# A change to a kernel

A Trainium2 kernel in raw Bass. Each change is traced through the code before it is run; then its result is given, and at the end why.

## The inputs

From the reference program:

~~~python
kernel_name = 'mk_decoder_postln_d4_seqx_r8_9e5bbc'
~~~

The reference program's inputs, by name, type and shape:

~~~text
x: float32 [4, 256, 256]
ctx_2048: float32 [4, 256, 256]
itok_BxS_13_99985: int32 [4, 256]
L0_attn_norm_scale: float32 [256]
L0_attn_split_scale: float32 [256]
L0_attn_Wq: float32 [256, 256]
L0_attn_Wk: float32 [128, 256]
L0_attn_Wv: float32 [128, 256]
L0_attn_Wo: float32 [256, 256]
L0_xattn_W_fc: float32 [256, 256]
L0_xattn_b_fc: float32 [256]
L0_xattn_W_q: float32 [256, 256]
L0_xattn_b_q: float32 [256]
L0_xattn_W_k: float32 [256, 256]
L0_xattn_b_k: float32 [256]
L0_xattn_W_v: float32 [256, 256, 1, 1]
L0_xattn_b_v: float32 [256]
L0_ffn_SU_ug: float32 [256]
L0_ffn_SU_dp: float32 [1024]
L0_ffn_Wscale_ug: float32 [2048]
L0_ffn_Wscale_dp: float32 [256]
L0_ffn_W_up: float32 [1024, 256]
L0_ffn_W_gate: float32 [1024, 256]
L0_ffn_W_down: float32 [256, 1024]
L1_attn_Wq: float32 [256, 256]
L1_attn_Wk: float32 [256, 256]
L1_attn_Wv: float32 [256, 256]
L1_attn_Wo: float32 [256, 256]
L1_xattn_Wh: float32 [2, 128, 128]
L1_xattn_wg_w: float32 [256, 256]
L1_xattn_wo_w: float32 [256, 256]
L1_xattn_gn_gamma: float32 [256]
L1_xattn_gn_beta: float32 [256]
L1_ffn_w1: float32 [1024, 256]
L1_ffn_b1: float32 [1024]
L1_ffn_w2: float32 [256, 1024]
L1_ffn_b2: float32 [256]
L2_attn_norm_w: float32 [256]
L2_attn_W_skip: float32 [256, 512]
L2_attn_W_in: float32 [256, 512]
L2_attn_conv_w: float32 [4, 1, 512]
L2_attn_conv_b: float32 [512]
L2_attn_W_delta_1: float32 [512, 128]
L2_attn_W_delta_2: float32 [128, 512]
L2_attn_b_delta_2: float32 [512]
L2_attn_W_B: float32 [512, 16]
L2_attn_W_C: float32 [512, 16]
L2_attn_A_log: float32 [512, 16]
L2_attn_W_D: float32 [512]
L2_attn_W_out: float32 [512, 256]
L2_xattn_Wq: float32 [256, 256]
L2_xattn_bq: float32 [256]
L2_xattn_Wkv: float32 [256, 512]
L2_xattn_bkv: float32 [512]
L2_xattn_Wp: float32 [256, 256]
L2_xattn_bp: float32 [256]
L2_ffn_gate_w: float32 [8, 256]
L2_ffn_w_up: float32 [704, 256]
L2_ffn_w_gate: float32 [704, 256]
L2_ffn_w_down: float32 [256, 704]
L2_ffn_up_A: float32 [8, 16, 256]
L2_ffn_up_B: float32 [8, 704, 16]
L2_ffn_gate_A: float32 [8, 16, 256]
L2_ffn_gate_B: float32 [8, 704, 16]
L2_ffn_down_A: float32 [8, 16, 704]
L2_ffn_down_B: float32 [8, 256, 16]
L3_attn_W_qkv: float32 [256, 768]
L3_attn_b_qkv: float32 [768]
L3_attn_W_out: float32 [256, 256]
L3_attn_b_out: float32 [256]
L3_ffn_gate_weight: float32 [64, 256]
L3_ffn_w_gate: float32 [64, 256, 96]
L3_ffn_w_up: float32 [64, 256, 96]
L3_ffn_w_down: float32 [64, 96, 256]
~~~

## The kernel

This version passes the check below. Parts that the changes do not touch are left out, as marked.

~~~python
from contextlib import ExitStack
import numpy as np
import concourse.bass as bass
from concourse import mybir
from concourse.alu_op_type import AluOpType as ALU
ACT = mybir.ActivationFunctionType
F32 = mybir.dt.float32
BF16 = mybir.dt.bfloat16
I32 = mybir.dt.int32
AX = mybir.AxisListType
P = 128
B, S, D = 4, 256, 256
T = B * S
TILES = T // P
DC = D // P
HALF = 512
HALVES = T // HALF
# ... lines 18 to 119 left out
class Core:
    def __init__(self, nc, ctx):
        self.nc, self.ctx = nc, ctx
# ... lines 123 to 125 left out
    def sem(self, name):
        if name not in self.sems:
            self.sems[name] = self.ctx.enter_context(self.nc.semaphore(name))
            self.base[name] = 0
        return self.sems[name]
# ... lines 131 to 135 left out
    def link(self, eng, name, ins):
        s = self.sem(name)
        self.base[name] += 1
        ins.then_inc(s, 1)
        eng.wait_ge(s, self.base[name])
    def sb(self, ctx, name, shape, dt=F32):
        return ctx.enter_context(self.nc.sbuf_tensor(name, shape, dt))
def attention_rings(k, ctx, label):
    k.probs, k.probsT = k.sb(ctx, label + "_probs", [P, 4, 2, S]), k.sb(ctx, label + "_probsT", [P, 3, 4, P])
def project(k, label, n, products, evacuate, on_sync=None, on_pool=None, on_dve=None, on_act=None,
# ... lines 146 to 149 left out
    filled, by_act, by_dve = k.sem("banks_filled"), k.sem("banks_emptied_by_act"), k.sem("banks_emptied_by_dve")
    f0, a0, d0 = k.at("banks_filled"), k.at("banks_emptied_by_act"), k.at("banks_emptied_by_dve")
    with nc.Block(label) as block:
        @block.tensor
        def _(pe):
            for g in range(n):
                if before is not None:
                    before[0](pe, g)
                if g >= 8:
                    if by_scalar(g - 8):
                        pe.wait_ge(by_act, a0 + acts(g - 8) + 1)
                    else:
                        pe.wait_ge(by_dve, d0 + g - 8 - acts(g - 8) + 1)
                for out, lhsT, rhs, start, stop, turn in products(g, k.bank(g % 8)):
                    last = nc.tensor.matmul(out, lhsT, rhs, start=start, stop=stop, is_transpose=turn,
                                            skip_group_check=True)
                last.then_inc(filled, 1)
        @block.scalar
        def _(act):
            if before is not None:
                before[1](act)
            for g in filter(by_scalar, range(n)):
                act.wait_ge(filled, f0 + g + 1)
                evacuate(g, k.bank(g % 8), nc.scalar, True).then_inc(by_act, 1)
            if on_act is not None:
                on_act(act)
        @block.vector
        def _(dve):
            if before is not None:
                before[2](dve)
            if on_dve is not None:
                on_dve(dve)
            for g in (g for g in range(n) if not by_scalar(g)):
                dve.wait_ge(filled, f0 + g + 1)
                evacuate(g, k.bank(g % 8), nc.vector, False).then_inc(by_dve, 1)
        if on_sync is not None:
            @block.sync
            def _(sp):
                on_sync(sp)
        if on_pool is not None:
            @block.gpsimd
            def _(pool):
                on_pool(pool)
# ... lines 193 to 199 left out
def scaled(nc, on_act, out, in_, scale, bias=None):
# ... lines 201 to 215 left out
        m, half = divmod(g, HALVES)
        cols = slice(half * HALF, (half + 1) * HALF)
# ... lines 218 to 227 left out
        c, half = divmod(g, HALVES)
# ... lines 229 to 232 left out
    m, half = divmod(g, HALVES)
    return m, slice(half * HALF, (half + 1) * HALF)
def layernorm_in(k, label, products, extras=(), times=1.0, out_scale=None, rows=None, eps=1e-5, turned_out=None):
# ... lines 236 to 248 left out
    with nc.Block(label) as block:
        @block.tensor
        def _(pe):
            for i in range(TILES + 3):
                if i < TILES:
                    if i >= 4:
                        pe.wait_ge(sum_taken, m0 + i - 3)
                    for out, lhsT, rhs, start, stop, turn in products(i, k.bank(i % 4)):
                        last = nc.tensor.matmul(out, lhsT, rhs, start=start, stop=stop, is_transpose=turn,
                                                skip_group_check=True)
                    last.then_inc(out_ready, 1)
                if i >= 3:
                    j = i - 3
                    pe.wait_ge(norm_done, n0 + j + 1)
                    if j >= 4:
                        pe.wait_ge(turned_taken, w0 + j - 3)
                    for c in range(DC):
                        last = nc.tensor.transpose(k.bank(4 + j % 4)[:, c * P:(c + 1) * P],
                                                   rows[:, j, c * P:(c + 1) * P], k.identity[:, :])
                    last.then_inc(rows_turned, 1)
        @block.vector
        def _(dve):
            for i in range(TILES + 2):
# ... lines 272 to 275 left out
                if i < TILES:
# ... lines 277 to 284 left out
                    if out_scale is not None:
                        add = nc.vector.scalar_tensor_tensor(r, bank, out_scale(i), src, ALU.mult, ALU.add)
                    elif residual:
                        add = nc.vector.scalar_tensor_tensor(r, src, times, bank, ALU.mult, ALU.add)
                    else:
                        add = nc.vector.tensor_copy(r, bank)
                    add.then_inc(sum_taken, 1)
                if 1 <= i <= TILES:
                    dve.wait_ge(combined, c0 + i)
                    nc.vector.tensor_scalar(var[:, i - 1:i], mv[:, i - 1, 1:2], eps, None, ALU.add).then_inc(var_ready, 1)
# ... lines 295 to 325 left out
        def _(act):
            for i in range(TILES):
                act.wait_ge(rows_turned, t0 + i + 1)
                turned_out(i, k.bank(4 + i % 4)).then_inc(turned_taken, 1)
        if store is not None:
            @block.sync
            def _(sp):
                for i in range(TILES):
                    sp.wait_ge(norm_done, n0 + i + 1)
                    sp.dma_start(store[i], rows[:, i, :]).then_inc(k.sem("stored"), 16)
                sp.wait_ge(k.sem("stored"), 16 * TILES)
# ... lines 337 to 339 left out
def attention(k, label, units, per_row, scores, values, ends, n_act=3, n_of=4, row_banks=1,
# ... lines 341 to 344 left out
    s_ready, mx_ready, exp_done, turned_, by_act, by_dve, added, row_done, row_copied, row_turned = (
        k.sem(s) for s in names)
# ... lines 347 to 356 left out
    with nc.Block(label) as block:
        @block.tensor
        def _(pe):
            def turn_row_back(row):
                pe.wait_ge(row_copied, rc0 + row + 1)
# ... lines 362 to 365 left out
            for i in range(units + 3):
# ... lines 367 to 373 left out
                if 2 <= i < units + 2:
                    u = i - 2
                    pe.wait_ge(exp_done, e0 + u + 1)
                    if u >= 3:
                        if on_act(u - 3):
                            pe.wait_ge(by_act, pa0 + acts(u - 3))
                        else:
                            pe.wait_ge(by_dve, pd0 + u - 2 - acts(u - 3))
# ... lines 382 to 387 left out
                if i >= 3:
# ... lines 389 to 391 left out
                    else:
                        pe.wait_ge(by_dve, pd0 + u + 1 - acts(u))
                    row = u // per_row
                    if u % per_row == 0 and row >= rows_open:
                        pe.wait_ge(row_done, r0 + row - rows_open + 1)
# ... lines 397 to 405 left out
        def _(dve):
            def end_row(row):
                if turn_back is not None:
                    dve.wait_ge(row_turned, rt0 + row + 1)
                if row:
                    dve.wait_ge(row_done, r0 + row)
                ends(dve, row, row_bank(row)).then_inc(row_done, 1)
            for i in range(units + 3):
# ... lines 414 to 420 left out
                if 2 <= i < units + 2 and not on_act(i - 2):
# ... lines 422 to 425 left out
                    nc.vector.tensor_copy(*turned_probs(u)).then_inc(by_dve, 1)
                if i >= 3 and (i - 2) % per_row == 0:
                    row = (i - 3) // per_row
                    dve.wait_ge(added, v0 + (row + 1) * per_row)
                    if turn_back is None:
                        end_row(row)
                    else:
                        if row >= 2:
                            dve.wait_ge(row_turned, rt0 + row - 1)
                        nc.vector.tensor_copy(turn_back[:, row % 2, :], k.bank(row_bank(row))).then_inc(row_copied, 1)
# ... lines 436 to 440 left out
        def _(act):
            for i in range(units + 2):
                if i < units:
                    act.wait_ge(mx_ready, m0 + i + 1)
                    if i >= 4:
                        act.wait_ge(turned_, t0 + i - 3)
                    for h in range(2):
                        n = chunks(i) * P
                        last = nc.scalar.activation(probs[:, i % 4, h, :n], k.bank(i % 3)[:, h * S:h * S + n],
                                                    ACT.Exp, bias=mx[:, i % 4, h:h + 1])
                    last.then_inc(exp_done, 1)
                if i >= 2 and on_act(i - 2):
                    u = i - 2
                    act.wait_ge(turned_, t0 + u + 1)
                    if u >= 3:
                        act.wait_ge(added, v0 + u - 2)
                    nc.scalar.activation(*turned_probs(u), ACT.Copy).then_inc(by_act, 1)
# ... lines 458 to 463 left out
def unit_of(u, pairs):
    row, pair = divmod(u, pairs)
    b, qt = divmod(row, S // P)
    return b, qt, pair
def head_sums_divided(k, heads, hd, out, first=0, slot=None):
# ... lines 469 to 477 left out
        c, cols = half_of(g)
# ... lines 479 to 484 left out
        def _(act):
            for i in range(TILES // 2):
                last = nc.scalar.activation(dst[:, i, :], src[:, i, :], ACT.Square, accum_out=k.ssq[:, i:i + 1])
            last.then_inc(k.sem("half_squared"), 1)
            act.wait_ge(k.sem("factors_ready"), k.at("factors_ready") + 1)
            for i in range(TILES // 2):
                nc.scalar.activation(dst[:, i, :], src[:, i, :], ACT.Copy, scale=k.inv[:, i:i + 1])
        @block.vector
        def _(dve):
            for i in range(TILES // 2, TILES):
                last = nc.vector.tensor_tensor_reduce(
                    out=dst[:, i, :], in0=src[:, i, :], in1=src[:, i, :], scale=1.0, scalar=0.0,
                    op0=ALU.mult, op1=ALU.add, accum_out=k.ssq[:, i:i + 1])
            k.link(dve, "dve_step", last)
            dve.wait_ge(k.sem("half_squared"), k.at("half_squared") + 1)
            finish(dve)
            nc.vector.engine_nop().then_inc(k.sem("factors_ready"), 1)
            for i in range(TILES // 2, TILES):
                nc.vector.tensor_scalar(dst[:, i, :], src[:, i, :], k.inv[:, i:i + 1], None, ALU.mult)
        @block.gpsimd
        def _(pool):
            pool.wait_ge(k.sem("power_base"), k.at("power_base") + 1)
            nc.gpsimd.tensor_tensor(k.powered[:, :], k.inv[:, :], k.powers[:, :], ALU.pow)\
                .then_inc(k.sem("power_done"), 1)
# ... lines 509 to 515 left out
def l0_attn(k, w):
# ... lines 517 to 519 left out
    with ExitStack() as ctx:
# ... lines 521 to 528 left out
        scale = k.sb(ctx, "l0_scale", [P, DC])
# ... lines 530 to 532 left out
            k.link(dve, "dve_step", nc.vector.tensor_tensor(scale[:, :], norm, split, ALU.mult))
            power(k, dve, nc.vector.tensor_scalar(k.inv[:, :], k.ssq[:, :], 1.0 / D, None, ALU.mult))
            k.link(dve, "dve_step", nc.vector.tensor_scalar(k.inv[:, :], k.powered[:, :], 1e-8, None, ALU.add))
# ... lines 536 to 570 left out
        def _(dve):
            steps(dve)
def swiglu(k, label, n, products, out, gate_scale=lambda g: 1.0, up_scale=lambda g: 1.0, first=None, mask=None,
# ... lines 574 to 578 left out
    with nc.Block(label) as block:
        @block.tensor
        def _(pe):
            for g in range(n):
                if g >= 4:
                    pe.wait_ge(gated_ready, d0 + g - 3)
                for out_, lhsT, rhs, start, stop in products(g, k.bank(2 * (g % 4)), k.bank(2 * (g % 4) + 1)):
                    last = nc.tensor.matmul(out_, lhsT, rhs, start=start, stop=stop, skip_group_check=True)
                last.then_inc(ready, 1)
        @block.scalar
        def _(act):
            for g in range(n):
                act.wait_ge(ready, g0 + g + 1)
                if g >= 4:
                    act.wait_ge(gated_ready, d0 + g - 3)
                nc.scalar.activation(k.gated[:, g % 4, :], k.bank(2 * (g % 4)), ACT.Silu,
                                     scale=gate_scale(g)).then_inc(silu_ready, 1)
        @block.vector
        def _(dve):
            if first is not None:
                first(dve)
            for g in range(n):
                dve.wait_ge(silu_ready, s0 + g + 1)
                nc.vector.scalar_tensor_tensor(out(g), k.bank(2 * (g % 4) + 1), up_scale(g), k.gated[:, g % 4, :],
                                               ALU.mult, ALU.mult).then_inc(gated_ready, 1)
                if mask is not None:
                    dve.wait_ge(gated_ready, d0 + g + 1)
                    nc.vector.tensor_tensor(out(g), out(g), mask(g), ALU.mult)
        if on_sync is not None:
            @block.sync
            def _(sp):
                on_sync(sp)
# ... lines 611 to 633 left out
def split_and_stack(k, label, select, sides):
# ... lines 635 to 639 left out
    def cast_parts(act):
        for j in range(count + 1):
            if j < count:
                n, c = pieces[j]
                _, src, parts, _ = sides[n]
                nc.scalar.activation(parts[:, 0, c], src[:, c], ACT.Copy).then_inc(cast, 1)
            if j >= 1:
# ... lines 647 to 649 left out
                nc.scalar.activation(parts[:, 1, c], src[:, c], ACT.Copy).then_inc(cast, 1)
# ... lines 651 to 666 left out
        side, _, parts, _ = sides[n]
# ... lines 668 to 679 left out
def attention16(k, label, ctx, select, q, kk, v1, out, mask=None):
# ... lines 681 to 684 left out
    for half in range(HALVES):
        cols = slice(half * HALF, (half + 1) * HALF)
# ... lines 687 to 689 left out
        def scores(u):
            b, qt, pair = unit_of(u, 8)
# ... lines 692 to 699 left out
        def values(u, bank, pT, half=half):
            b, qt, pair = unit_of(u, 8)
# ... lines 702 to 706 left out
def l0_xattn(k, w):
# ... lines 708 to 710 left out
    with ExitStack() as ctx:
# ... lines 712 to 723 left out
        def steps(pool):
# ... lines 725 to 746 left out
def l0_ffn(k, w):
# ... lines 748 to 751 left out
    with ExitStack() as ctx:
# ... lines 753 to 759 left out
        def steps(dve):
# ... lines 761 to 839 left out
def l1_xattn(k, w):
# ... lines 841 to 844 left out
    with ExitStack() as ctx:
# ... lines 846 to 877 left out
            k.link(dve, "dve_step", nc.vector.tensor_tensor(flat, flat, m, ALU.mult))
            k.link(dve, "dve_step", nc.vector.scalar_tensor_tensor(flat, flat, -1.0, flat, ALU.mult, ALU.max))
# ... lines 880 to 885 left out
        def with_gamma(i, bank):
            for c in range(DC):
                last = nc.scalar.activation(yT[:, c, i * P:(i + 1) * P], bank[:, c * P:(c + 1) * P], ACT.Identity,
                                            scale=gamma[:, c:c + 1], bias=beta[:, c:c + 1])
# ... lines 890 to 896 left out
def quantise_rows(k, label, src, width, weights_mean, qrows, alpha):
# ... lines 898 to 904 left out
    with nc.Block(label) as block:
        @block.scalar
        def _(act):
            for i in range(TILES):
                ins = nc.scalar.activation(k.squares[:, :width], src[:, i, :], ACT.Square, accum_out=k.ssq[:, i:i + 1])
                if i + 1 < TILES:
                    k.link(act, "act_step", ins)
            ins.then_inc(squared, 1)
            for i in filter(by_act, range(TILES)):
                act.wait_ge(added, d0 + i + 1)
                nc.scalar.activation(qrows[:, i, :], k.wide[:, i % 2, :width], ACT.Copy, bias=-ROUND).then_inc(taken, 1)
        @block.vector
        def _(dve):
# ... lines 918 to 923 left out
            k.link(dve, "dve_step", nc.vector.tensor_scalar(s[:, 1, :], k.powered[:, :], width ** -0.5, None, ALU.mult))
            k.link(dve, "dve_step", nc.vector.tensor_tensor(s[:, 2, :], s[:, 0, :], s[:, 1, :], ALU.mult))
            k.link(dve, "dve_step", nc.vector.tensor_scalar(s[:, 2, :], s[:, 2, :], 1e-5, None, ALU.max))
            k.link(dve, "dve_step", nc.vector.reciprocal(s[:, 3, :], s[:, 2, :]))
            k.link(dve, "dve_step", nc.vector.tensor_scalar(s[:, 3, :], s[:, 3, :], 127.0, None, ALU.mult))
            k.link(dve, "dve_step", nc.vector.tensor_tensor(s[:, 3, :], s[:, 3, :], s[:, 1, :], ALU.mult))
            k.link(dve, "dve_step", nc.vector.tensor_scalar(alpha[:, :], s[:, 2, :], weights_mean, 1.0 / 127,
                                                            ALU.mult, ALU.mult))
            for i in range(TILES):
# ... lines 933 to 937 left out
                nc.vector.tensor_scalar(k.wide[:, i % 2, :width], src[:, i, :], s[:, 3, i:i + 1], ROUND,
                                        ALU.mult, ALU.add).then_inc(added, 1)
# ... lines 940 to 944 left out
        def _(pool):
            pool.wait_ge(k.sem("power_base"), k.at("power_base") + 1)
            nc.gpsimd.tensor_tensor(k.powered[:, :], k.inv[:, :], k.powers[:, :], ALU.pow)\
                .then_inc(k.sem("power_done"), 1)
# ... lines 949 to 954 left out
def l1_ffn(k, w):
# ... lines 956 to 958 left out
    with ExitStack() as ctx:
# ... lines 960 to 970 left out
            def _(act):
                nc.scalar.activation(sign1[:, :, :], w1, ACT.Sign)
                nc.scalar.activation(sign2[:, :, :], w2, ACT.Sign)
            @block.vector
            def _(dve):
                for n, wn in enumerate((w1, w2)):
                    nc.vector.tensor_reduce(sums[:, n:n + 1], wn, AX.XY, ALU.add, apply_absolute_value=True)
# ... lines 978 to 990 left out
        def first(g, bank):
# ... lines 992 to 1008 left out
def l3_attn(k, w):
# ... lines 1010 to 1012 left out
    with ExitStack() as ctx:
# ... lines 1014 to 1019 left out
        def steps(pool):
# ... lines 1021 to 1037 left out
        project(k, "l3_q", 4, features_out(wq, k.XT),
                lambda g, bank, eng, on_act: scaled(nc, on_act, qT[:, g // 2, half_of(g)[1]], bank, hd ** -0.5,
                                                    bq4[:, g // 2:g // 2 + 1]), on_pool=v_bias)
# ... lines 1041 to 1043 left out
def l3_xattn(k, w):
    nc, experts, per_expert = k.nc, 4, 12500 // 4
    with ExitStack() as ctx:
        k.gated = k.sb(ctx, "l3x_gated", [P, 4, HALF])
# ... lines 1048 to 1059 left out
                k.link(dve, "dve_step", nc.vector.tensor_tensor(own[:, e, :], own[:, e, :], own[:, e + 1, :],
                                                                ALU.subtract))
# ... lines 1062 to 1070 left out
        swiglu(k, "l3x_swiglu", experts * 4, gate_up, h_out, first=choose,
# ... lines 1072 to 1078 left out
def l2_attn(k, w):
    nc, chunks, states = k.nc, 4, 16
    wsi, wd1, wout = w("wsi", DC), w("wd1", chunks), w("wout", chunks)
    wd2, wbc, conv, alog = w("wd2"), w("wbc", chunks), w("conv", chunks), w("alog", chunks)
    norm, conv_b, bd2, dskip, pick = (w(n) for n in ("norm", "conv_b", "bd2", "dskip", "pick"))
    with ExitStack() as ctx:
        area = [k.sb(ctx, f"l2_area{i}", [P, chunks * T]) for i in range(4)]
        xpad = k.sb(ctx, "l2_xpad", [P, chunks, B, 3 + S])
        xn = area[0][:, :TILES * D].rearrange("p (i d) -> p i d", d=D)
        xnT = area[0][:, TILES * D:].rearrange("p (c t) -> p c t", t=T)
        flat = lambda t: t[:, :].rearrange("p (c t) -> p c t", t=T)
        delta, gate, x, tmp = (flat(a) for a in area)
        dx = tmp
        bc = k.sb(ctx, "l2_bc", [96, T])
        bc3 = k.sb(ctx, "l2_bc3", [96, T], BF16)
# ... lines 1094 to 1100 stand in the diff
            nc.vector.tensor_copy(pick_bf[:, :], pick[0:96, :])
            k.link(dve, "dve_step", nc.vector.memset(k.powers[:, :], -0.5))
            power(k, dve, nc.vector.tensor_scalar(k.inv[:, :], k.ssq[:, :], 1.0 / D, 1e-5, ALU.mult, ALU.add))
            k.link(dve, "dve_step", nc.vector.tensor_copy(k.inv[:, :], k.powered[:, :]))
        rms_rows(k, "l2_rms", k.X, xn, finish)
        project(k, "l2_turned", DC * HALVES, turned(k, xn),
                lambda g, bank, eng, on_act: scaled(nc, on_act, xnT[:, g // 2, half_of(g)[1]], bank,
                                                    norm[:, g // 2:g // 2 + 1]))
        into = lambda first: lambda g, bank: features_out(wsi, xnT)(g + HALVES * first, bank)
        project(k, "l2_in", HALVES * chunks, into(chunks),
                lambda g, bank, eng, on_act: copy(nc, on_act, xpad[:, g // 2, 2 * (g % 2):2 * (g % 2) + 2, 3:],
                                                  bank.rearrange("p (b t) -> p b t", b=2)))
        convolved = k.sem("l2_convolved")
        def convolve(dve):
            for c in range(chunks):
                out = tmp[:, c, :].rearrange("p (b t) -> p b t", b=B)
                k.link(dve, "dve_step", nc.vector.tensor_scalar(out, xpad[:, c, :, 0:S], conv[:, c, 0:1], None,
                                                                ALU.mult))
                for j in range(1, 4):
                    ins = nc.vector.scalar_tensor_tensor(out, xpad[:, c, :, j:j + S], conv[:, c, j:j + 1], out,
                                                         ALU.mult, ALU.add)
# ... lines 1122 to 1128 left out
        project(k, "l2_skip", HALVES * chunks, into(0),
                lambda g, bank, eng, on_act: nc.scalar.activation(gate[:, g // 2, half_of(g)[1]], bank, ACT.Silu),
                on_dve=convolve, on_act=activate)
        def small(g, bank):
            cols = slice(g % 2 * HALF, (g % 2 + 1) * HALF)
# ... lines 1134 to 1137 left out
        def small_out(g, bank, eng, on_act):
            cols = slice(g % 2 * HALF, (g % 2 + 1) * HALF)
            return copy(nc, on_act, d1[:, cols], bank) if g < 2 else copy(nc, on_act, bc[:, cols], bank[:96, :])
        project(k, "l2_delta1_bc", 4, small, small_out)
        def split_bc(dve):
            k.link(dve, "dve_step", nc.vector.tensor_copy(bc3[:, :], bc[:, :]))
            k.link(dve, "dve_step", nc.vector.tensor_tensor(bc[:, :], bc[:, :], bc3[:, :], ALU.subtract))
            nc.vector.tensor_copy(bc3[32:64, :], bc[32:64, :])
            k.link(dve, "dve_step", nc.vector.tensor_copy(bc3[64:96, :], bc[64:96, :]))
            k.link(dve, "dve_step", nc.vector.tensor_tensor(bc[64:96, :], bc[64:96, :], bc3[64:96, :], ALU.subtract))
            nc.vector.tensor_copy(bc3[64:96, :], bc[64:96, :])
        def z_out(g, bank, eng, on_act):
            c, cols = half_of(g)
            nc.scalar.activation(delta[:, c, cols], bank, ACT.Identity, bias=bd2[:, c:c + 1])
            return nc.scalar.activation(tmp[:, c, cols], bank, ACT.Abs, bias=bd2[:, c:c + 1])
        project(k, "l2_delta2", chunks * HALVES,
                lambda g, bank: [(bank, wd2[:, g // 2 * P:(g // 2 + 1) * P], d1[:, half_of(g)[1]], True, True, False)],
                z_out, on_dve=split_bc)
        log_ready, act_step = k.sem("l2_log_ready"), "act_step"
        with nc.Block("l2_softplus") as block:
            @block.scalar
            def _(act):
                nc.scalar.activation(a_neg[:, :, :], alog, ACT.Exp)
                k.link(act, act_step, nc.scalar.activation(tmp, tmp, ACT.Exp, scale=-1.0))
                for c in range(chunks):
                    nc.scalar.activation(tmp[:, c, :], tmp[:, c, :], ACT.Ln, bias=1.0).then_inc(log_ready, 1)
                nc.scalar.activation(a_neg[:, :, :], a_neg[:, :, :], ACT.Copy, scale=-1.0)
            @block.vector
            def _(dve):
                for c in range(chunks):
                    dve.wait_ge(log_ready, c + 1)
# ... lines 1169 to 1279 stand in the diff
                            dve.wait_ge(summed, 2 * i + e + 1)
                            k.link(dve, "dve_step", nc.vector.scalar_tensor_tensor(
                                yT[:, c, :], x[:, c, :], dskip[:, c:c + 1], spread(4 + 2 * e), ALU.mult, ALU.add))
                            nc.vector.tensor_tensor(yT[:, c, :], yT[:, c, :], gate[:, c, :], ALU.mult)\
                                .then_inc(k.sem("l2_gated"), 1)
        layernorm_in(k, "l2_out", rows_out(wout, yT, D, chunks), times=2.0)
def fake_quantised(k, dve, x, groups, size, m, inv, t):
    nc = k.nc
    k.link(dve, "dve_step", nc.vector.tensor_reduce(m, x, AX.X, ALU.max, apply_absolute_value=True))
    k.link(dve, "dve_step", nc.vector.tensor_scalar(m, m, 1.0 / 127, 1e-8, ALU.mult, ALU.max))
    k.link(dve, "dve_step", nc.vector.reciprocal(inv, m))
    k.link(dve, "dve_step", nc.vector.tensor_tensor(x, x, inv.unsqueeze(2).broadcast_to([P, groups, size]), ALU.mult))
    k.link(dve, "dve_step", nc.vector.tensor_scalar(x, x, ROUND, -ROUND, ALU.add, ALU.add))
def l2_xattn(k, w):
# ... lines 1294 to 1298 left out
    with ExitStack() as ctx:
# ... lines 1300 to 1324 left out
        def biases(pool):
            nc.gpsimd.memset(q_stack[:, :, :, :], 0.0)
            nc.gpsimd.memset(k_stack, 0.0)
            for g in range(2 * TILES):
                pool.wait_ge(emptied[g % 2], empty0[g % 2] + g // 2 + 1)
                rows = (q if g < TILES else kk)[:, g % TILES, :]
                nc.gpsimd.tensor_tensor(rows, rows, bq if g < TILES else bk, ALU.add)
        project(k, "l2x_qkv", 20, qkv, qkv_out, on_pool=biases)
# ... lines 1333 to 1337 left out
            def _(dve):
                nc.vector.tensor_copy(f16_id[:, :], k.identity[:, :])
                k.link(dve, "dve_step", nc.vector.tensor_scalar(q[:, :, :], q[:, :, :], hd ** -0.5, None, ALU.mult))
                fake_quantised(k, dve, by_group(q), groups, hd, q_s[:, :], inv[:, :], None)
                nc.vector.engine_nop().then_inc(rounded_q, 1)
                nc.vector.tensor_copy(part(q_stack[:, :, :, :], 0), by_group(q))
                nc.vector.tensor_copy(part(q_stack[:, :, :, :], 1), by_group(q))
            @block.scalar
            def _(act):
                act.wait_ge(rounded_q, 1)
                nc.scalar.activation(part(q_stack[:, :, :, :], 2), by_group(q), ACT.Copy)
# ... lines 1349 to 1355 left out
            k.link(dve, "dve_step", nc.vector.tensor_tensor(
                x, x, k_s[:, :].unsqueeze(2).broadcast_to([P, groups, hd]), ALU.mult))
            for n in range(3):
                k.link(dve, "dve_step", nc.vector.tensor_copy(part(k_stack, n), x))
                if n < 2:
                    k.link(dve, "dve_step", nc.vector.tensor_tensor(x, x, part(k_stack, n), ALU.subtract))
# ... lines 1362 to 1380 left out
        scores, max_, exp, rounded, turned_, by_act, by_dve, added, row_done = (k.sem("l2x_" + n) for n in names)
        on_act = lambda u: u % 4 != 3
        acts = lambda u: sum(on_act(n) for n in range(u + 1))
        with nc.Block("l2x_attention") as block:
            @block.tensor
            def _(pe):
                for i in range(units + 4):
# ... lines 1388 to 1397 left out
                    if 2 <= i < units + 2:
                        u = i - 2
                        pe.wait_ge(rounded, u + 1)
                        if u >= 2:
                            pe.wait_ge(*((by_act, acts(u - 2)) if on_act(u - 2) else (by_dve, u - 1 - acts(u - 2))))
# ... lines 1403 to 1406 left out
                    if i >= 4:
                        u = i - 4
                        tile, h = divmod(u, heads)
                        pe.wait_ge(*((by_act, acts(u)) if on_act(u) else (by_dve, u + 1 - acts(u))))
# ... lines 1411 to 1417 left out
            def _(dve):
                for i in range(units + 4):
# ... lines 1420 to 1424 left out
                        k.link(dve, "dve_step", nc.vector.tensor_reduce(
                            mx[:, i % 4, 0:1], k.psum[:, 2 * (i % 2):2 * (i % 2) + 2, :], AX.XY, ALU.max, negate=True))
                        nc.vector.tensor_scalar(mx[:, i % 4, 1:2], mx[:, i % 4, 0:1], q_s[:, i:i + 1], None,
                                                ALU.mult).then_inc(max_, 1)
                    if 1 <= i <= units:
# ... lines 1430 to 1433 left out
                        nc.vector.tensor_scalar(e16[:, u % 3, :], e[:, u % 3, :], 255.0, 1024.0,
                                                ALU.mult, ALU.add).then_inc(rounded, 1)
                    if 2 <= i < units + 2 and not on_act(i - 2):
# ... lines 1437 to 1440 left out
                        nc.vector.tensor_scalar(pT[:, u % 3, :, :], k.bank(4 + u % 2).bitcast(F16)
                                                .rearrange("p (c t) -> p c t", c=TILES), -1024.0, None,
                                                ALU.add).then_inc(by_dve, 1)
                    if i >= 4 and (i - 3) % heads == 0:
# ... lines 1445 to 1448 left out
                        k.link(dve, "dve_step", nc.vector.reciprocal(k.recip[:, :], sums[:, tile % 2, :]))
                        k.link(dve, "dve_step", nc.vector.tensor_scalar(k.recip[:, :], k.recip[:, :], 1.0 / 255, None,
                                                                        ALU.mult))
                        nc.vector.tensor_tensor(
                            o[:, tile, :].rearrange("p (h d) -> p h d", h=heads),
                            k.bank(6 + tile % 2)[:, :D].rearrange("p (h d) -> p h d", h=heads),
                            k.recip[:, :].unsqueeze(2).broadcast_to([P, heads, hd]), ALU.mult).then_inc(row_done, 1)
# ... lines 1456 to 1481 left out
def l2_ffn(k, w):
# ... lines 1483 to 1489 left out
    with ExitStack() as ctx:
# ... lines 1491 to 1520 left out
        pair = lambda step: (4, 0, 2)[step % 3]
        first_pair, second_pair = lambda u: pair(2 * u), lambda u: pair(2 * u + 1)
        with nc.Block("l2f_experts") as block:
# ... lines 1524 to 1610 left out
            def _(dve):
# ... lines 1612 to 1620 left out
                k.link(dve, "dve_step", nc.vector.tensor_copy(index_f[:, :, :], index[:, :, :]))
# ... lines 1622 to 1645 left out
                def mask_down(half):
# ... lines 1647 to 1649 left out
                    k.link(dve, "dve_step", nc.vector.scalar_tensor_tensor(
                        down[:, cols], k.bank(7), 2.0, mask[:, 1, cols], ALU.mult, ALU.mult))
                    nc.vector.tensor_tensor(down[:, cols], down[:, cols], part[:, :], ALU.add).then_inc(down_masked, 1)
                for i in range(units + 1):
# ... lines 1654 to 1660 left out
                    if i >= 1:
# ... lines 1662 to 1669 left out
                        nc.vector.tensor_tensor(t_up[:rows, ring, :], k.bank(second_pair(u))[:rows, :],
                                                base[:rows, ring, 0, :], ALU.add).then_inc(up_added, 1)
                        dve.wait_ge(gate_copied, u + 1)
                        nc.vector.tensor_tensor(t_gate[:rows, ring, :], k.bank(second_pair(u) + 1)[:rows, :],
                                                base[:rows, ring, 1, :], ALU.add).then_inc(gate_added, 1)
# ... lines 1675 to 1694 left out
            def _(pool):
                for u in range(units):
                    m, rows, ring = u % chunks, rows_of[u % chunks], u % 2
                    pool.wait_ge(first_weighed, u + 1)
                    pool.wait_ge(second_weighed, u + 1)
                    nc.gpsimd.tensor_tensor(mixed[:rows, m, half_cols(u)], ch[:rows, 0, ring, :],
                                            ch[:rows, 1, ring, :], ALU.add).then_inc(mixed_added, 1)
            @block.scalar
            def _(act):
                for g in range(4):
                    act.wait_ge(low_filled, g + 1)
                    nc.scalar.activation(low[:, g // 2, g % 2 * HALF:(g % 2 + 1) * HALF], k.bank(g),
                                         ACT.Copy).then_inc(low_copied, 1)
                act.wait_ge(base_filled, 1)
                nc.scalar.activation(base[:, 0, 0, :], k.bank(first_pair(0)), ACT.Copy).then_inc(up_copied, 1)
# ... lines 1710 to 1713 left out
                for n in range(4):
                    nc.scalar.activation(mask[:, n // 2, n % 2 * HALF:(n % 2 + 1) * HALF], k.bank(n),
                                         ACT.Copy).then_inc(masks_copied, 1)
                act.wait_ge(shares_filled, 1)
                for n in range(4):
                    nc.scalar.activation(share[:, n // 2, n % 2 * HALF:(n % 2 + 1) * HALF], k.bank(n),
                                         ACT.Copy).then_inc(shares_copied, 1)
                for i in range(1, units + 1):
                    if i < units:
# ... lines 1723 to 1726 left out
                        nc.scalar.activation(base[:rows, i % 2, 0, :], k.bank(first_pair(i))[:rows, :],
                                             ACT.Copy).then_inc(up_copied, 1)
# ... lines 1729 to 1745 left out
def l3_ffn(k, w):
# ... lines 1747 to 1749 left out
    with ExitStack() as ctx:
# ... lines 1751 to 1772 left out
        spread = lambda t: t.unsqueeze(2).broadcast_to([P, TILES, experts])
        with nc.Block("l3f_route") as block:
            @block.vector
            def _(dve):
                nc.vector.memset(zeros[:, :], 0.0)
                k.link(dve, "dve_step", nc.vector.tensor_reduce(mx[:, :], p[:, :, :], AX.X, ALU.max))
                nc.vector.tensor_tensor(p[:, :, :], p[:, :, :], spread(mx[:, :]), ALU.subtract).then_inc(max_ready, 1)
                dve.wait_ge(exp_ready, 1)
                k.link(dve, "dve_step", nc.vector.tensor_reduce(total[:, :], p[:, :, :], AX.X, ALU.add))
                k.link(dve, "dve_step", nc.vector.reciprocal(total[:, :], total[:, :]))
                k.link(dve, "dve_step", nc.vector.tensor_tensor(p[:, :, :], p[:, :, :], spread(total[:, :]), ALU.mult))
# ... lines 1784 to 1789 left out
                k.link(dve, "dve_step", nc.vector.tensor_scalar(kept[:, :, :], kept[:, :, :], 0.0, None, ALU.is_lt))
                k.link(dve, "dve_step", nc.vector.tensor_tensor(p[:, :, :], p[:, :, :], kept[:, :, :], ALU.mult))
                k.link(dve, "dve_step", nc.vector.tensor_reduce(total[:, :], p[:, :, :], AX.X, ALU.add))
# ... lines 1793 to 1795 left out
            def _(act):
                act.wait_ge(max_ready, 1)
                nc.scalar.activation(p[:, :, :], p[:, :, :], ACT.Exp).then_inc(exp_ready, 1)
# ... lines 1799 to 1804 left out
        with nc.Block("l3f_experts") as block:
            @block.sync
            def _(sp):
                sp.dma_start(k.c_scratch, cT[:, :]).then_inc(stored, 16)
                def load_rows(first, slot):
                    low, high = slot * P // inter, (slot * P + P - 1) // inter
                    split_at = high * inter - slot * P
                    for e, rows in ((low, slice(0, split_at)), (high, slice(split_at, P))):
                        sp.dma_start(c_all[rows, slot, :], k.c_scratch[first + e].unsqueeze(0)
                                     .broadcast_to([rows.stop - rows.start, T])).then_inc(rows_loaded[slot], 16)
# ... lines 1815 to 1855 left out
            def _(act):
                with act.Fori(0, tiles // slots) as i:
                    for n in range(2 * slots):
                        act.wait_ge(gate_up, 2 * slots * i + n + 1)
                        act.wait_ge(h_ready, 2 * slots * i + n + 1)
                        nc.scalar.activation(silu[:, n % 2, :], k.bank(2 * (n % 2)),
                                             ACT.Silu).then_inc(silu_ready, 1)
# ... lines 1863 to 1887 left out
def decoder(nc, layouts, x, ctxT, consts, tokens, packs, expert_gu, expert_down, out):
    with ExitStack() as ctx:
# ... lines 1890 to 1892 left out
        sb = lambda name, shape, dt=F32: k.sb(ctx, name, shape, dt)
        k.psum = ctx.enter_context(nc.psum_tensor("psum", [P, 8, HALF], F32))
        k.bank = lambda i: k.psum[:, i, :]
# ... lines 1896 to 1916 left out
        first, later = k.sem("inputs_loaded"), k.sem("context_loaded")
        with nc.Block("start") as block:
            @block.sync
            def _(sp):
                sp.dma_start(k.X[:, :, :], x).then_inc(first, 16)
                sp.dma_start(k.consts[:, :], consts).then_inc(first, 16)
                load(sp, 0)
                sp.dma_start(k.ctxT[:, :, :], ctxT).then_inc(later, 16)
                sp.wait_ge(first, 32)
            @block.vector
            def _(dve):
                nc.vector.memset(k.minus_half[:, :], -0.5)
                nc.vector.memset(k.ones[:, :], 1.0)
                dve.wait_ge(first, 32)
                nc.vector.tensor_copy(k.identity_bf[:, :], k.identity[:, :])
# ... lines 1932 to 1934 left out
                def _(sp):
                    if n + 1 < len(STAGES):
                        load(sp, n + 1)
                    if stage in packs:
                        sp.wait_ge(loaded[n % 2], 16 * loads[n % 2])
                    if n == 1:
                        sp.wait_ge(later, 16)
# ... lines 1942 to 1953 left out
    cols = lambda v: v.reshape(T, D).T.reshape(DC, P, T).transpose(1, 0, 2)
# ... lines 1955 to 1974 left out
~~~

## The check

Each version is built for the chip and then run in the instruction-level simulator with its race detector on. The run must end, and the outputs must be finite and agree with the reference within bounds. A version can fail by a data race, a semaphore race, a deadlock, NaN or inf, wrong values, a read of memory that it has not written, or a refusal by the build. The simulator fills memory that was never written with NaN and refuses most reads of bytes that still belong to an earlier tile.

## Change 1, to the kernel above

~~~diff
--- before.py
+++ after.py
@@ -1094,7 +1094,7 @@
         pick_bf = k.sb(ctx, "l2_pick", [96, 32], BF16)
         d1 = k.sb(ctx, "l2_d1", [P, T])
         a_neg = k.sb(ctx, "l2_a_neg", [P, chunks, states])
-        decay, drive = k.sb(ctx, "l2_decay", [P, 2, T]), k.sb(ctx, "l2_drive", [P, 4, T])
+        drive = k.sb(ctx, "l2_drive", [P, 4, T])
         state = k.sb(ctx, "l2_state", [P, 2, T])
         def finish(dve):
             nc.vector.memset(xpad[:, :, :, 0:3], 0.0)
@@ -1169,111 +1169,146 @@
                     k.link(dve, "dve_step", nc.vector.scalar_tensor_tensor(delta[:, c, :], delta[:, c, :], 0.0,
                                                                            tmp[:, c, :], ALU.max, ALU.add))
                     nc.vector.tensor_tensor(dx[:, c, :], delta[:, c, :], x[:, c, :], ALU.mult)
-        names = ("b_spread", "c_spread", "b_copied", "b_used", "driven", "decay_ready", "decay_used",
-                 "weighed", "summed")
-        b_spread, c_spread, b_copied, b_used, driven, decay_ready, decay_used, weighed, summed = (
+        names = ("b_spread", "c_spread", "b_copied", "c_copied", "driven", "decay_ready", "decay_used",
+                 "weighed_by_dve", "weighed_by_pool", "summed")
+        b_spread, c_spread, b_copied, c_copied, driven, decay_ready, decay_used, by_dve, by_pool, summed = (
             k.sem("l2_" + n) for n in names)
-        b_copy = xpad[:, :, :, :].rearrange("p c b t -> p (c b t)")[:, :2 * T].rearrange("p (n t) -> p n t", n=2)
+        padded = xpad[:, :, :, :].rearrange("p c b t -> p (c b t)")
+        b_copy = padded[:, :2 * T].rearrange("p (n t) -> p n t", n=2)
+        c_copy = padded[:, 2 * T:3 * T]
         steps = [(pair, n) for pair in range(2) for n in range(states)]
-        by_batch = lambda t: t.rearrange("p (b t) -> p b t", b=B)
+        last_step = len(steps) - 1
+        on_pool = lambda i, e: e == 1 and i % 2 == 1
+        pool_count = lambda i: i // 2
+        dve_count = lambda i, e: 2 * i + e + 1 - pool_count(i)
         yT = flat(area[0])
+        decay_bank = lambda half: k.bank(2 + half).rearrange("p (b t) -> p b t", b=2)
+        spread = lambda first: k.psum[:, first:first + 2, :].rearrange("p b t -> p (b t)")
         with nc.Block("l2_scan") as block:
             @block.tensor
             def _(pe):
+                def wait_for_product(i, e):
+                    if on_pool(i, e):
+                        pe.wait_ge(by_pool, pool_count(i + 1))
+                    else:
+                        pe.wait_ge(by_dve, dve_count(i, e))
+                def wait_for_c_used(i):
+                    if on_pool(i, 1):
+                        pe.wait_ge(by_dve, dve_count(i, 0))
+                        pe.wait_ge(c_copied, pool_count(i + 1))
+                    else:
+                        pe.wait_ge(by_dve, dve_count(i, 1))
                 def sums(i, e):
-                    pe.wait_ge(weighed, 2 * i + e + 1)
-                    _, n = steps[i]
+                    wait_for_product(i, e)
+                    n = steps[i][1]
                     for half in range(HALVES):
                         last = nc.tensor.matmul(k.bank(4 + 2 * e + half), k.identity[:, :],
                                                 drive[:, (2 * i + e) % 4, half * HALF:(half + 1) * HALF],
                                                 start=n == 0, stop=n == states - 1, skip_group_check=True)
                     last.then_inc(summed, 1)
+                def spread_row(row):
+                    for half in range(HALVES):
+                        last = nc.tensor.matmul(k.bank(half), pick_bf[:, row:row + 1].broadcast_to([96, P]),
+                                                bc3[:, half * HALF:(half + 1) * HALF], start=True, stop=True)
+                    return last
                 def spread_b(i):
-                    n = steps[i][1]
-                    if i:
-                        pe.wait_ge(b_used, i)
-                    for half in range(HALVES):
-                        last = nc.tensor.matmul(k.bank(half), pick_bf[:, n:n + 1].broadcast_to([96, P]),
-                                                bc3[:, half * HALF:(half + 1) * HALF], start=True, stop=True)
-                    last.then_inc(b_spread, 1)
+                    if i == 1:
+                        pe.wait_ge(b_copied, 1)
+                    elif i >= 2:
+                        wait_for_c_used(i - 2)
+                    spread_row(steps[i][1]).then_inc(b_spread, 1)
                 def spread_c(i):
-                    n = steps[i][1]
-                    if i:
-                        pe.wait_ge(weighed, 2 * i)
-                    for half in range(HALVES):
-                        last = nc.tensor.matmul(k.bank(2 + half), pick_bf[:, states + n:states + n + 1]
-                                                .broadcast_to([96, P]),
-                                                bc3[:, half * HALF:(half + 1) * HALF], start=True, stop=True)
-                    last.then_inc(c_spread, 1)
+                    if i < last_step:
+                        pe.wait_ge(b_copied, i + 2)
+                    else:
+                        wait_for_c_used(i - 1)
+                    spread_row(states + steps[i][1]).then_inc(c_spread, 1)
                 spread_b(0)
+                spread_b(1)
                 spread_c(0)
                 for i in range(len(steps)):
-                    if i + 1 < len(steps):
-                        spread_b(i + 1)
                     if i == states:
                         pe.wait_ge(k.sem("l2_gated"), 2)
                     sums(i, 0)
-                    if i + 1 < len(steps):
+                    if i + 2 <= last_step:
+                        spread_b(i + 2)
+                    if i < last_step:
                         spread_c(i + 1)
                     sums(i, 1)
             @block.gpsimd
             def _(pool):
-                for i, (pair, n) in enumerate(steps):
+                def drives(i):
                     pool.wait_ge(b_copied, i + 1)
-                    if i:
-                        pool.wait_ge(decay_used, 2 * i)
-                    if i >= 2:
-                        pool.wait_ge(summed, 2 * i - 2)
-                    nc.gpsimd.tensor_tensor(drive[:, (2 * i + 1) % 4, :], dx[:, 2 * pair + 1, :],
-                                            b_copy[:, i % 2, :], ALU.mult).then_inc(driven, 1)
+                    for e in range(2):
+                        if i >= 2:
+                            pool.wait_ge(summed, 2 * i - 3 + e)
+                        nc.gpsimd.tensor_tensor(drive[:, (2 * i + e) % 4, :], dx[:, 2 * steps[i][0] + e, :],
+                                                b_copy[:, i % 2, :], ALU.mult).then_inc(driven, 1)
+                drives(0)
+                for i in range(len(steps)):
+                    if i < last_step:
+                        drives(i + 1)
+                    if on_pool(i, 1):
+                        pool.wait_ge(c_copied, pool_count(i + 1))
+                        pool.wait_ge(decay_used, 4 * i + 4)
+                        nc.gpsimd.tensor_tensor(drive[:, (2 * i + 1) % 4, :], state[:, 1, :], c_copy,
+                                                ALU.mult).then_inc(by_pool, 1)
             @block.scalar
             def _(act):
                 def copy_b(i):
                     act.wait_ge(b_spread, i + 1)
                     if i >= 2:
-                        act.wait_ge(driven, i - 1)
-                    nc.scalar.activation(b_copy[:, i % 2, :], k.psum[:, 0:2, :].rearrange("p b t -> p (b t)"),
-                                         ACT.Copy).then_inc(b_copied, 1)
+                        act.wait_ge(driven, 2 * i - 2)
+                    nc.scalar.activation(b_copy[:, i % 2, :], spread(0), ACT.Copy).then_inc(b_copied, 1)
+                def copy_c(i):
+                    act.wait_ge(c_spread, i + 1)
+                    if i >= 2:
+                        act.wait_ge(by_pool, pool_count(i))
+                    nc.scalar.activation(c_copy, spread(0), ACT.Copy).then_inc(c_copied, 1)
+                def decays(i, e):
+                    pair, n = steps[i]
+                    c = 2 * pair + e
+                    for half in range(HALVES):
+                        h = 4 * i + 2 * e + half
+                        if h >= 2:
+                            act.wait_ge(decay_used, h - 1)
+                        source = delta[:, c, half * HALF:(half + 1) * HALF].rearrange("p (b t) -> p b t", b=2)
+                        nc.scalar.activation(decay_bank(half)[:, :, 1:], source[:, :, 1:], ACT.Exp,
+                                             scale=a_neg[:, c, n:n + 1]).then_inc(decay_ready, 1)
                 copy_b(0)
+                copy_b(1)
+                act.wait_ge(k.sem("l2_starts_cleared"), 1)
+                for i in range(len(steps)):
+                    decays(i, 0)
+                    if i and i + 1 <= last_step:
+                        copy_b(i + 1)
+                    decays(i, 1)
+                    if on_pool(i, 1):
+                        copy_c(i)
+            @block.vector
+            def _(dve):
+                for half in range(HALVES):
+                    cleared = nc.vector.memset(decay_bank(half)[:, :, 0:1], 0.0)
+                cleared.then_inc(k.sem("l2_starts_cleared"), 1)
                 for i, (pair, n) in enumerate(steps):
                     for e in range(2):
-                        if 2 * i + e >= 2:
-                            act.wait_ge(decay_used, 2 * i + e - 1)
-                        c = 2 * pair + e
-                        nc.scalar.activation(by_batch(decay[:, e, :])[:, :, 1:], by_batch(delta[:, c, :])[:, :, 1:],
-                                             ACT.Exp, scale=a_neg[:, c, n:n + 1]).then_inc(decay_ready, 1)
-                    if i + 1 < len(steps):
-                        copy_b(i + 1)
-            @block.vector
-            def _(dve):
-                spread = lambda b: k.psum[:, b:b + 2, :].rearrange("p b t -> p (b t)")
-                k.link(dve, "dve_step", nc.vector.memset(decay[:, :, :].rearrange("p e (b t) -> p e b t", b=B)
-                                                         [:, :, :, 0:1], 0.0))
-                def drive_first(i):
-                    dve.wait_ge(b_copied, i + 1)
-                    if i >= 2:
-                        dve.wait_ge(summed, 2 * i - 3)
-                    nc.vector.tensor_tensor(drive[:, 2 * i % 4, :], dx[:, 2 * steps[i][0], :], spread(0),
-                                            ALU.mult).then_inc(b_used, 1)
-                drive_first(0)
-                for i, (pair, n) in enumerate(steps):
-                    for e in range(2):
-                        dve.wait_ge(decay_ready, 2 * i + e + 1)
-                        if e == 0:
-                            dve.wait_ge(b_used, i + 1)
-                        else:
-                            dve.wait_ge(driven, i + 1)
-                        if i:
-                            dve.wait_ge(weighed, 2 * i + e - 1)
-                        nc.vector.tensor_tensor_scan(state[:, e, :], decay[:, e, :], drive[:, (2 * i + e) % 4, :], 0.0,
-                                                     ALU.mult, ALU.add).then_inc(decay_used, 1)
+                        dve.wait_ge(driven, 2 * i + e + 1)
+                        if i and on_pool(i - 1, e):
+                            dve.wait_ge(by_pool, pool_count(i))
+                        elif i:
+                            dve.wait_ge(by_dve, dve_count(i - 1, e))
+                        for half in range(HALVES):
+                            cols = slice(half * HALF, (half + 1) * HALF)
+                            dve.wait_ge(decay_ready, 4 * i + 2 * e + half + 1)
+                            nc.vector.tensor_tensor_scan(state[:, e, cols], k.bank(2 + half),
+                                                         drive[:, (2 * i + e) % 4, cols], 0.0,
+                                                         ALU.mult, ALU.add).then_inc(decay_used, 1)
                     dve.wait_ge(c_spread, i + 1)
                     for e in range(2):
-                        dve.wait_ge(decay_used, 2 * i + e + 1)
-                        nc.vector.tensor_tensor(drive[:, (2 * i + e) % 4, :], state[:, e, :], spread(2),
-                                                ALU.mult).then_inc(weighed, 1)
-                    if i + 1 < len(steps):
-                        drive_first(i + 1)
+                        if not on_pool(i, e):
+                            dve.wait_ge(decay_used, 4 * i + 2 * e + 2)
+                            nc.vector.tensor_tensor(drive[:, (2 * i + e) % 4, :], state[:, e, :], spread(0),
+                                                    ALU.mult).then_inc(by_dve, 1)
                     if n == states - 1:
                         for e in range(2):
                             c = 2 * pair + e
~~~

### Trace

1. Hunks in order.
- Buffers: the SBUF tensor `l2_decay` goes; `drive` and `state` stay.
- Names: `b_used` and `weighed` go; `c_copied`, `by_dve`, `by_pool` and `l2_starts_cleared` come. `c_copy` is carved from `xpad`; `decay_bank` is PSUM banks 2-3; `spread` moves outward.
- Tensor queue: B and C rows now share banks 0-1, with new waits.
- Pool queue: computes both drives, and the `e == 1` product of odd steps.
- Scalar queue: decays go to PSUM by halves; `copy_c` on odd steps.
- Vector queue: PSUM memsets, scans by halves, the remaining products.

2. Space and names. `padded` has 4·4·259 = 4144 elements per partition; `c_copy` ends at 3·1024 = 3072, so it fits, and it does not meet `b_copy` (0 to 2047). The convolution that reads `xpad` belongs to an earlier block. SBUF shrinks. `spread(4 + 2 * e)` in the unchanged tail still resolves, to two banks.

3. Counting. `pool_count(i) = i // 2` is the number of odd steps below i. `dve_count` gives (0,0)=1, (0,1)=2, (1,0)=3, (2,0)=4+1-1=4, (2,1)=5. Vector increments run 1, 2, 3, skip for Pool, 4, 5, so they agree. For odd i, `pool_count(i + 1)` is 1 at i=1, 8 at i=15 and 16 at i=31, matching Pool's increments. Each of these semaphores is incremented from one queue.

4. Do the B and C rows overwrite each other in banks 0-1? The order is b0, b1, c0, then b(i+2), c(i+1) per trip. b1 waits `b_copied` 1 and c0 waits 2. At i=0, b2 waits `by_dve` 2, both readers of c0. c1 waits `b_copied` 3. At i=1, b3 waits `by_dve` 3 and `c_copied` 1, that is the Vector product and the Scalar copy of c1. At i=29, b31 waits for c29 and c30 waits `b_copied` 32. At i=30 there is no B row, and c31 takes `wait_for_c_used(30)`. Every overwrite follows its readers.

5. Decay in PSUM. `h = 4i + 2e + half` uses bank 2 + h%2; the previous user is h-2, whose scan is increment h-1, and `act.wait_ge(decay_used, h - 1)` is exactly that. The scan waits `4i + 2e + half + 1` = h+1 on `decay_ready`. Scalar writing bank 3 while Vector scans bank 2 concerns different banks.

Are the zero columns ordered before the scan? The Scalar queue waits `l2_starts_cleared` before its first decay, and the scan waits on that decay. The increment sits on the second memset only; ScalarE and VectorE queues are strict FIFO, and the first memset has the second behind it and a cross-engine round trip before any scan. Later decays write `[:, :, 1:]`, leaving the zeros. Each half holds two batches, so the restart with 0.0 at column 512 is a batch start anyway.

6. Operands. The scan has one PSUM input (`k.bank(2 + half)`) and one SBUF input, which the Trainium skill's PSUM page permits; two would be read wrongly. The activation and memset write fp32 to PSUM. Pool's operands `state`, `c_copy`, `dx`, `b_copy` and `drive` are all SBUF.

7. Drive slots. `drives(i)` waits `summed` 2i-3+e, which is the sum of (i-2, e), the last reader of slot (2i+e)%4. For i=2: 1 and 2. For i=31: 59 and 60. The scan waits `driven` 2i+e+1. Pool's product waits `decay_used` 4i+4 before overwriting the slot and reading `state[:, 1, :]`; Vector's waits 4i+2e+2. The next scan over `state` waits `by_pool` or `by_dve` for step i-1. `b_copy[i % 2]` is refilled after `driven` 2i-2, both drives of i-2. `copy_c(i)` waits `by_pool` (i-1)/2, every earlier Pool reader of `c_copy`.

8. Deadlock? Trip 0: PE holds `sums(0, 1)` behind c1, which needs `b_copied` 3. ACT reaches `copy_b(2)` after `decays(1, 0)`, needing `decay_used` 4, which step 0's scans supply; b2 needs `by_dve` 2, already due. Pool's `drives(2)` waits `summed` 2, supplied after c1. Nothing closes a cycle.

Trip 15: Vector stops at `summed` 32. `sums(15, 1)` stands behind b17 and c16. c16 needs `b_copied` 18, issued after `decays(16, 0)`, which needs `decay_used` 64, all of step 15's scans. b17 needs `c_copied` 8, from `copy_c(15)`, itself after c15 of trip 14. Pool runs `drives(16)` (needs `summed` 29 and 30), then the product that raises `by_pool` to 8. All proceed, and `sums(16, 0)` then waits `l2_gated` 2 before it reuses banks 4-7.

Trip 31: `copy_c(31)` needs `c_spread` 32 and `by_pool` 15, and PE finishes with `summed` 64.

9. Does `yT`, laid over `delta`, get written too early? At the end of step 15 it writes chunks 0-1. Scalar's decays for pair 1 read chunks 2-3; the chunk 0-1 reads finished before `decay_ready` 64, which Vector has awaited.

10. Who reads banks 0-1 at once? On odd i, `copy_c(i)` waits `c_spread` i+1 and Vector's product (i,0) waits the same count. `copy_c` follows `decays(i, 1)`; the product follows the scans of (i,1). Nothing orders one read against the other, and 1024 columns of copy can outlast one 512-column scan. The bytes are not changed, so no value depends on the order. The Trainium skill's PSUM page, however, says that ScalarE and VectorE reads of one bank and quadrant at once raise a collision on silicon. The earlier version made its second reader wait `b_copied`, so it did not overlap reads. Whether the race detector treats two unordered reads as a conflict is not shown by the printed lines; this remains the open risk.

11. Weighing. All write/read and write/write pairs are ordered, the counts agree over odd and even steps, and the waits form no cycle. The riskiest new access is the shared read of banks 0-1 by `copy_c` and the Vector product; its overwrite is closed by `pe.wait_ge(by_dve, dve_count(i, 0))` with `pe.wait_ge(c_copied, pool_count(i + 1))`, but its overlap is closed by no line. If the version fails, a bank conflict there is the expected form. A pass is the more likely forecast, since two reads change no data.

Verdict before the run: it passes the check (chance of passing: 68 in 100).

### Result

The version failed with a data race.

~~~text
PsumBankConflict: PSUM bank conflict (core 0): DVE READ(psum) and the earlier Activation READ(psum) both use PSUM bank 0, partitions 0-31, and nothing orders them: the earlier instruction is Activation instruction #481 and engine DVE is only synchronized with Activation instructions through #480.
Prior Instruction I-6805 : ACT Activation wait:S[l2_c_spread]>=2 out=[dt.float32@l2_xpad_set+2048:[[4144, 128], [1, 1024]]] in=[dt.float32@psum_set:[[4096, 128], [1, 1024]], 0, 1, 0] func=ActivationFunctionType.Copy  update:S[l2_c_copied]++1
Current Instruction I-7211 : DVE TensorTensor wait:S[l2_decay_used]>=6 out=[dt.float32@l2_drive_set+2048:[[4096, 128], [1, 1024]]] in=[dt.float32@l2_state_set:[[2048, 128], [1, 1024]], dt.float32@psum_set:[[4096, 128], [1, 1024]]] op=AluOpType.mult  update:S[l2_weighed_by_dve]++1
~~~

## Trying a fix

Step 10 found it: at i=1, Activation #481 (`copy_c`) and the Vector product behind `l2_decay_used` 6 both read bank 0 after `c_spread` 2. Vector is synchronized through #480 only. On odd steps it must wait for `c_copied`; even steps have no second reader.

~~~diff
--- before.py
+++ after.py
@@ -1305,4 +1305,6 @@
                                                          ALU.mult, ALU.add).then_inc(decay_used, 1)
                     dve.wait_ge(c_spread, i + 1)
+                    if on_pool(i, 1):
+                        dve.wait_ge(c_copied, pool_count(i + 1))
                     for e in range(2):
                         if not on_pool(i, e):
~~~

For odd i, `pool_count(i + 1)` counts `copy_c(i)`, so its read of banks 0-1 ends before the product's. That copy needs scans already issued and the previous Pool product, never this Vector product, so no cycle forms. B copies and C readers are already separated by `b_copied` and the C-used waits. The remaining risk is a later race or wrong value that the early stop hid; the recounted slots and counts make that unlikely. Chance of passing: 90 in 100.

The patched version passed the check.

The run confirms that the added wait orders the two reads of banks 0-1 and that the early stop hid no further fault that this check finds; the patched version was not run on a chip. The patch cures the fault. It gives up the overlap of `copy_c(i)` with Vector's product on odd steps, and leaves even steps and the rest of the change as they were.

## Why change 1 failed

The rule, that two engines may not touch one bank and quadrant at once even when both read, is stated by the message and by the Trainium skill's PSUM page. Before the change, `drive_first` waited `b_copied`, so Vector's read of banks 0-1 followed Scalar's copy.

A run on a chip is exposed too: that page measured overlapping ScalarE and VectorE reads raising `PSUM_COLLISION` on every execute, with the colliding readers mostly getting wrong data. This kernel on a chip: not run.

The trace in hindsight. Step 10 found the exact pair and then let it go: "Whether the race detector treats two unordered reads as a conflict is not shown by the printed lines". The check's wording names a data race without saying whether two reads count, but the skill page cited in that step counts reads against reads. Its clause "no value depends on the order" contradicts the page, by which colliding reads return wrong data. Step 11 repeated this as "two reads change no data" and forecast a pass.

Step 11's "All write/read and write/write pairs are ordered" left out read/read, the one class that mattered. The deciding counts in steps 3, 4 and 7 hold, and the patched version keeps those waits.

To carry over. When a change gives a second engine its own read of a PSUM bank, check that some wait orders the ScalarE and VectorE reads against each other, not only against the next write: overlapping reads of one bank and quadrant are a conflict.
